# A change to a kernel

A Trainium2 kernel in raw Bass. Each change is traced through the code before it is run; then its result is given, and at the end why.

## The inputs

From the reference program:

~~~python
kernel_name = 'mk_adaln_attn_ffn_d1_seqx_r4_3b4c06'
~~~

The reference program's inputs, by name, type and shape:

~~~text
x: float32 [32, 64, 1024]
itok_B_0_2: int32 [32]
itok_B_0_7: int32 [32]
L0_cond_W: float32 [1024, 1024]
L0_cond_lora_A: float32 [5, 1024, 32]
L0_cond_lora_B_w: float32 [1024, 32]
L0_attn_w_qkv: float32 [1536, 1024]
L0_attn_b_qkv: float32 [1536]
L0_attn_w_o: float32 [1024, 1024]
L0_attn_b_o: float32 [1024]
L0_cond2_W: float32 [1024, 1024]
L0_cond2_Wr: float32 [8, 1024]
L0_cond2_A: float32 [8, 16, 1024]
L0_cond2_B: float32 [8, 1024, 16]
L0_ffn_W_base: float32 [1024, 1024]
L0_ffn_b_base: float32 [1024]
L0_ffn_W_router: float32 [8, 1024]
L0_ffn_A: float32 [8, 16, 1024]
L0_ffn_B: float32 [8, 1024, 16]
~~~

## The kernel

This version passes the check below. Parts that the changes do not touch are left out, as marked.

~~~python
import numpy as np
import concourse.bass as bass
from concourse import mybir
from collections import namedtuple
from contextlib import ExitStack
F32 = mybir.dt.float32
F32R = mybir.dt.float32r
BF16 = mybir.dt.bfloat16
I32 = mybir.dt.int32
ALU = mybir.AluOpType
ACT = mybir.ActivationFunctionType
AX = mybir.AxisListType
P = 128
BATCH, SEQ, D = 32, 64, 1024
TOK = BATCH * SEQ
UNITS = TOK // P
BPU = P // SEQ
KT = D // P
HEADS, KVH, HD = 32, 8, 32
GRP = HEADS // KVH
QUADS = KVH // 4
QKV = (HEADS + 2 * KVH) * HD
QK = (HEADS + KVH) * HD
BANK = 512
NCH = QKV // BANK
LAB, LR = 5, 32
EXP, ER = 8, 16
ERS = EXP * ER
GATED = EXP + ERS
FOUT = D + GATED
FCOLS = FOUT + GATED
FCH = 256
SCALE = float(HD) ** -0.5
LORA_SCALE = 0.5
MOE_SCALE = 2.0
LANG_BIAS = 5.0
HALF = KT // 2
def need(engine, semaphore, value):
    if isinstance(value, int) and value <= 0:
        return
    engine.wait_ge(semaphore, value)
Programs = namedtuple("Programs", "sync scalar gpsimd vector tensor")
def build(nc, a):
    with ExitStack() as ctx:
        names = {}
        def sem(name):
            if name not in names:
                names[name] = ctx.enter_context(nc.semaphore(name))
            return names[name]
        a = dict(a, attn=nc.dram_tensor("attn_scratch", (UNITS, P, KT * P), F32, kind="Internal").ap())
        psum = ctx.enter_context(nc.psum_tensor("psum", [P, 8, BANK], F32))
        with ExitStack() as shared:
            _, lb1_h = (shared.enter_context(nc.sbuf_tensor(n, shape, dt)) for n, shape, dt in (
                ("slots_0_1", [P, 2, D], F32), ("lb_h", [P, KT, P], F32R)))
        ring = ctx.enter_context(nc.sbuf_tensor("ring", [P, 4, D], F32))
        with ExitStack() as shared:
            _, x1, x1_out, a_raw, index = (shared.enter_context(nc.sbuf_tensor(n, shape, dt)) for n, shape, dt in (
                ("x_place", [P, 2, D], F32), ("x1", [P, D], F32), ("x1_out", [P, D], F32),
                ("a_raw", [P, BPU, KT, LR], F32), ("index", [1, BATCH], I32)))
# ... lines 60 to 71 stand in the diff
        with nc.Block() as block:
            @block.sync
            def _(sp):
                for stage in (folding1, attend, folding2, forward):
                    stage.sync(sp)
            @block.scalar
            def _(act):
                for stage in (folding1, attend, folding2, forward):
                    stage.scalar(act)
            @block.gpsimd
            def _(pool):
                for stage in (folding1, attend, folding2, forward):
                    stage.gpsimd(pool)
            @block.vector
            def _(dve):
                for stage in (folding1, attend, folding2, forward):
                    stage.vector(dve)
            @block.tensor
            def _(pe):
                for stage in (folding1, attend, folding2, forward):
                    stage.tensor(pe)
def halves(c, b):
    flat = c[:, b, :, :].rearrange("p k c -> p (k c)")
    return flat[:, 0:D], flat[:, D:2 * D]
def by_tile(flat):
    return flat.rearrange("p (k t) -> p k t", k=KT)
class Fold:
    TILES = KT + 1
# ... lines 100 to 112 stand in the diff
        self.lb_raw = ring[:, 3, 0:KT * self.lr].rearrange("p (k r) -> p k r", k=KT)
        self.lb_loaded, self.lb_high, self.lb_low = sem(f"{tag}_lb_loaded"), sem(f"{tag}_lb_high"), sem(f"{tag}_lb_low")
        self.w_loaded = [sem(f"{tag}_w_loaded{k}") for k in range(KT)]
        self.w_high, self.w_low = sem(f"{tag}_w_high"), sem(f"{tag}_w_low")
        self.chunk_loaded = [sem(f"{tag}_chunk_loaded{h}") for h in range(2)]
        self.chunk_high, self.chunk_low = sem(f"{tag}_chunk_high"), sem(f"{tag}_chunk_low")
        self.done = sem(f"{tag}_tile_done")
        self.w_free = sem(f"{tag}_w_free")
        self.out_high, self.out_low = sem(f"{tag}_out_high"), sem(f"{tag}_out_low")
    def later_chunks(self, engine, step):
        pairs = (self.chunks - 2) // 2
        if pairs > 1:
            with engine.Fori(0, pairs) as j:
                step(j, 1, FCH, False)
                step(j + 1, 0, FCH, False)
        for ch in range(2 * pairs + 1 if pairs > 1 else 1, self.chunks):
            last = ch == self.chunks - 1
            step(ch // 2, ch % 2, self.last_width if last else FCH, last)
    def buffer(self, e):
        return (e + self.odd) % 2
    def half(self, h):
        return slice(h * HALF, (h + 1) * HALF)
    def raw_chunk(self, h):
# ... lines 136 to 141 stand in the diff
        sp.dma_start(self.raw_chunk(h), self.c_dram[bass.ds(ch, 1), :, self.half(h), :].rearrange("o p k c -> (o p) k c")).then_inc(self.chunk_loaded[h], 16)
    def load_next_chunk(self, sp, ch):
        for h in range(2):
            sp.wait_ge(self.chunk_low, 2 * ch - 1 + h)
            self.load_chunk(sp, ch, h)
    def load_w(self, sp, k):
        sp.dma_start(self.w_raw[k], self.w_dram[:, k, :]).then_inc(self.w_loaded[k], 16)
    def load_lora(self, sp):
        sp.dma_start(self.lb_raw, self.lb_dram).then_inc(self.lb_loaded, 16)
    def high_half(self, act, ch, e, h):
        act.wait_ge(self.chunk_loaded[h], 16 * (ch + 1))
        act.activation(self.c_h[:, self.buffer(e), self.half(h), :], self.raw_chunk(h), ACT.Copy).then_inc(self.chunk_high, 1)
    def high_chunk(self, act, ch, e):
        for h in range(2):
            self.high_half(act, ch, e, h)
    def high_w(self, act, k):
        act.wait_ge(self.w_loaded[k], 16)
        act.activation(self.w_h[:, k, :], self.w_raw[k], ACT.Copy).then_inc(self.w_high, 1)
    def high_lora(self, act):
        act.wait_ge(self.lb_loaded, 16)
        act.wait_ge(self.w_low, KT)
        for r in range(0, self.high_cols, self.lr):
            last = act.activation(self.lb_h[:, :, r:r + self.lr], self.lb_raw, ACT.Copy)
        last.then_inc(self.lb_high, 1)
# ... lines 166 to 171 stand in the diff
            if self.FIRST <= i < KT:
                act.wait_ge(self.out_low, i - self.FIRST + 1)
            self.high_out(act, i, 0, 0, FCH, self.first_ps(i))
    def high_later(self, act, beside_last, before_end=None):
        def step(j, e, width, last):
            ch = 2 * j + e
# ... lines 178 to 185 stand in the diff
                    else:
                        self.high_chunk(act, ch + 1, 1 - e)
        self.later_chunks(act, step)
    def low_half(self, dve, ch, e, h):
        dve.wait_ge(self.chunk_high, 2 * ch + h + 1)
        high = self.c_h[:, self.buffer(e), self.half(h), :]
        dve.tensor_tensor(self.c_l[:, self.buffer(e), self.half(h), :], self.raw_chunk(h), high.bitcast(F32), ALU.subtract).then_inc(self.chunk_low, 1)
    def low_chunk(self, dve, ch, e):
        for h in range(2):
            self.low_half(dve, ch, e, h)
    def low_lora(self, dve):
        dve.wait_ge(self.lb_high, 1)
        high = self.lb_h[:, :, 0:self.lr].bitcast(F32)
        if self.narrow:
            dve.tensor_copy(self.lb_l[:, :, 0:self.high_cols], self.lb_h[:, :, 0:self.high_cols].bitcast(F32))
            dve.memset(self.lb_l[:, :, self.high_cols:P].bitcast(F32), 0.0)
            low = self.lb_h[:, :, self.high_cols:P]
        else:
            low = self.lb_l[:, :, :]
        dve.tensor_tensor(low, self.lb_raw, high, ALU.subtract).then_inc(self.lb_low, 1)
    def low_out(self, dve, i, j, e, width, src):
        pairs = [(self.out_l(i, j, e, width), self.out_h(i, j, e, width), src)] if i < KT else self.lora_l(j, e, width, src)
        for lo, hi, part in pairs:
            last = dve.tensor_tensor(lo, part, hi.bitcast(F32), ALU.subtract)
        last.then_inc(self.out_low, 1)
    def low_first(self, dve):
        for i in range(self.TILES):
            dve.wait_ge(self.out_high, i + 1)
            self.low_out(dve, i, 0, 0, FCH, self.first_ps(i))
    def low_later(self, dve, before_end=None):
        def step(j, e, width, last):
            ch = 2 * j + e
# ... lines 218 to 247 stand in the diff
            self.products(pe, self.first_ps(KT), KT, k, 0, FCH, k == 0)
    def later(self, pe):
        def step(j, e, width, last):
            ch = 2 * j + e
            for g in range(0, self.TILES, self.GROUP):
                for k in range(KT):
                    if g == 0 and k % HALF == 0:
                        pe.wait_ge(self.chunk_low, 2 * ch + k // HALF + 1)
# ... lines 256 to 266 stand in the diff
        w_raw = [raw[:, k, :] for k in range(KT)]
    chunks = QKV // FCH
    p1_h, p1_l = sb("p1_h", [P, chunks - 1, KT, FCH]), sb("p1_l", [P, chunks - 1, KT, FCH])
    end_h, end_l = sb("end_h", [P, KT, FCH + BPU * LR]), sb("end_l", [P, KT, FCH + BPU * LR])
    pb = sb("pb", [P, QKV])
    with ExitStack() as st:
        w_h, w_l = sb("w_h", [P, KT, D], stack=st), sb("w_l", [P, KT, D], stack=st)
        lb_l = sb("lb_l", [P, KT, P], stack=st)
    def part(p1, end):
        def columns(i, j, e, w):
            if isinstance(j, int) and 2 * j + e == chunks - 1:
                return end[:, i, 0:w]
            return p1[:, bass.ds(2 * j + e, 1), i, :].rearrange("p o c -> p (o c)")
        return columns
    def up(j, e, w):
        return pb[:, bass.ds((2 * j + e) * FCH, w)]
    def low_rows(j, e, w, src):
# ... lines 284 to 290 stand in the diff
def folding_qkv(fold, begin_next):
    def sync(sp):
        for k in range(KT):
            if k < 2:
                fold.load_chunk(sp, 0, k)
            fold.load_w(sp, k)
        fold.load_lora(sp)
        def step(j, e, width, last):
            fold.load_next_chunk(sp, 2 * j + e)
        fold.later_chunks(sp, step)
    def scalar(act):
        for k in range(KT):
            if k < 2:
                fold.high_half(act, 0, 0, k)
            fold.high_w(act, k)
        fold.high_chunk(act, 1, 1)
        fold.high_lora(act)
        fold.high_first(act)
        fold.high_later(act, begin_next)
    def gpsimd(pool):
        pass
    def vector(dve):
        for k in range(KT):
            if k < 2:
                fold.low_half(dve, 0, 0, k)
            fold.low_w(dve, k)
        fold.low_chunk(dve, 1, 1)
        fold.low_lora(dve)
        fold.low_first(dve)
        fold.low_later(dve)
    def tensor(pe):
        for k in range(KT):
            fold.first(pe, k)
        fold.first_lora(pe)
        fold.later(pe)
    return Programs(sync, scalar, gpsimd, vector, tensor)
def load_unit(sp, sem, a, ring, u, half):
    cols = slice(half * HALF * P, (half + 1) * HALF * P)
    sp.dma_start(ring[:, 3, cols], a["x_t"][bass.ds(u, 1), :, half * HALF:(half + 1) * HALF, :]
                 .rearrange("o p k t -> (o p) (k t)")).then_inc(sem(f"x_in{half}"), 16)
def attention(nc, a, sem, keep, psum, ring, c_h, c_l, a_raw, index, fold1, fold2):
    def sb(name, shape, dt=F32):
        return keep.enter_context(nc.sbuf_tensor(name, shape, dt))
    w_h, w_l, pb = fold1.weights_h, fold1.weights_l, fold1.pb
    x_raw = by_tile(ring[:, 3, :])
    x_h, x_l = (by_tile(part) for part in halves(c_h, 0))
    a_h, a_l = (w[1][:, :, FCH:FCH + BPU * LR] for w in (w_h, w_l))
# ... lines 338 to 341 left out
    NH = HEADS + KVH
# ... lines 343 to 352 left out
    attn = ring[:, 2, :].rearrange("p (k b t) -> p k b t", k=KT, b=BPU)
# ... lines 354 to 359 left out
    out = [psum[:, n, :].rearrange("p (o c) -> p o c", o=2) for n in range(2)] + [psum[:, 2, 0:FCH], psum[:, 3, 0:FCH]]
    down_ps = psum[:, 3, FCH:FCH + BPU * LR]
    s_ps, t_ps = psum[:, 4:6, :], psum[:, 6:8, :]
# ... lines 363 to 376 left out
        sem(n) for n in ("s_done", "s_max", "s_sub", "s_exp", "s_sum", "s_inv", "s_norm"))
# ... lines 378 to 389 left out
    TURNS = [(0, ["k0", "k1", 0, 1]), (1, [2, 3, 4, 5]), (0, [6, 7])]
# ... lines 391 to 400 left out
    def sync(sp):
        def load_x(u):
            for half in range(2):
                need(sp, x_low, 2 * u + half - 1)
                load_unit(sp, sem, a, ring, u, half)
# ... lines 406 to 410 left out
        def step(u, main, score, value, nxt):
# ... lines 412 to 419 left out
            if score and not main:
# ... lines 421 to 425 left out
                sp.wait_ge(fold2.w_low, fold2.early)
# ... lines 427 to 432 left out
        sp.wait_ge(fold1.lb_low, 1)
        for half in range(2):
            load_unit(sp, sem, a, ring, 0, half)
        sp.wait_ge(fold1.done, fold1.TILES * (fold1.chunks - 1))
# ... lines 437 to 439 left out
        sp.wait_ge(fold1.done, fold1.TILES * fold1.chunks)
        for dst, src in consts:
            sp.dma_start(dst, src).then_inc(const_in, 16)
# ... lines 443 to 446 left out
    def high_x(act, u, half):
        act.wait_ge(x_in[half], 16 * (u + 1))
        need(act, half_done, 2 * u + half - 1)
        act.activation(x_h[:, ks(half), :], x_raw[:, ks(half), :], ACT.Copy).then_inc(x_high, 1)
    def high_a(act, u):
        act.wait_ge(a_in, 32 * (u + 1))
        need(act, low_done, u)
        act.activation(a_h[:, :, :].rearrange("p k (b r) -> p b k r", b=BPU), a_raw[:, :, :, :], ACT.Copy).then_inc(a_high, 1)
# ... lines 455 to 458 left out
    def scalar(act):
        def queries(v, turn, at, n0, n1):
            return act.activation(q_h[:, :, n0:n1, :].rearrange("p b n t -> p n b t"), q_ps(turn, at, n1 - n0), ACT.Copy)
        def values_out(w, b):
# ... lines 463 to 465 left out
            act.activation(attn[:, :, b, :], s_ps[:, b, :].rearrange("p (k t) -> p k t", k=KT), ACT.Copy).then_inc(pv_out, 1)
        def probs_high(w, b):
            act.wait_ge(pt_done, 2 * w + b + 1)
            act.activation(pt_h[:, :, :, :, :].rearrange("p q j g t -> p q (j g t)"), t_ps[:, :, :], ACT.Copy).then_inc(pt_high, 1)
        def exp_scores(v, b, sums):
            act.wait_ge(s_sub, 2 * v + b + 1)
            if sums:
                for g in range(2):
                    for c in range(KVH):
                        last = act.activation(prob[:, 0, g, c, :], prob[:, 0, g, c, :], ACT.Exp, scale=SCALE, accum_out=ssum[:, 0, g, c:c + 1])
            else:
                last = act.activation(prob[:, b, :, :, :], prob[:, b, :, :, :], ACT.Exp, scale=SCALE)
            last.then_inc(s_exp, 1)
        def step(u, main, score, value, nxt):
# ... lines 480 to 482 left out
            if score:
                act.wait_ge(qkv_out, v + 1)
                act.activation(v_hl[:, 0, :, :, :, :].rearrange("p q j h d -> p (q j h d)"), qkv[:, QK:QKV], ACT.Copy).then_inc(v_high, 1)
# ... lines 486 to 499 left out
            if score:
                act.wait_ge(qk_t, 3 * v + 1)
                need(act, k_low, v)
                act.activation(keys[:, :], t_ps[:, 0, 0:QUADS * P], ACT.Copy).then_inc(k_out, 1)
# ... lines 504 to 507 left out
                for c in range(4):
                    act.activation(k_h[:, :, :, c, :].rearrange("p q b t -> p (q b) t"), k_tiles(), ACT.Copy, scale=hmask[:, c:c + 1]).then_inc(k_high, 1)
# ... lines 510 to 514 left out
                for b in range(BPU):
                    for h in range(2):
                        last = act.activation(diag(vb_h, b, h), v_hl[b * SEQ:(b + 1) * SEQ, 0, :, :, h, :].bitcast(F32), ACT.Copy)
                last.then_inc(vb_high, 1)
# ... lines 519 to 530 left out
            if main:
                act.wait_ge(low_done, u + 1)
                for b in range(BPU):
                    rows = slice(b * SEQ, (b + 1) * SEQ)
                    last = act.activation(low4[rows, :, :], down_ps[rows, b * LR:(b + 1) * LR].unsqueeze(1).to_broadcast([SEQ, 4, LR]), ACT.Copy, scale=LORA_SCALE)
                last.then_inc(low_copied, 1)
                act.wait_ge(low_t, u + 1)
                act.activation(lows[:, :], low_ps, ACT.Copy).then_inc(low_high, 1)
# ... lines 539 to 541 left out
            elif main:
# ... lines 543 to 545 left out
        act.activation(mask_r[:, :], mask_f[:, 0:BANK], ACT.Copy)
        act.activation(mask_l[:, :], mask_f[:, BANK:BANK + P], ACT.Copy).then_inc(mask_ready, 1)
        fold2.high_chunk(act, 0, 0)
        steps(act, step)
    def gpsimd(pool):
# ... lines 551 to 562 left out
        def step(u, main, score, value, nxt):
            v = u - 1
            if score:
# ... lines 566 to 568 left out
                pool.tensor_tensor(roped[:, :, :, 1], roped[:, :, :, 1], rot_t[:, 1, :, :], ALU.add).then_inc(rotated, 1)
# ... lines 570 to 581 left out
        pool.wait_ge(fold1.done, fold1.TILES * fold1.chunks)
# ... lines 583 to 585 left out
    def vector(dve):
        def rotate(v, part):
            pairs = qkv[:, 0:QK].rearrange("p (h i two) -> p h i two", i=HD // 2, two=2)
            for n, (dst, table) in enumerate(((roped[:, :, :, part], (cos, sin)[part]), (rot_t[:, part, :, :], (sin, cos)[part]))):
                last = dve.tensor_tensor(dst, pairs[:, :, :, n], table[:, :].unsqueeze(1).to_broadcast([P, NH, HD // 2]), ALU.mult)
            last.then_inc((rot_re, rot_im)[part], 1)
# ... lines 592 to 602 left out
        def inverse_sum(v, b, summed=False):
            dve.wait_ge(s_exp, 2 * v + b + 1)
            if not summed:
                dve.tensor_reduce(row(ssum, b), flat(b), AX.X, ALU.add).then_inc(s_sum, 1)
                dve.wait_ge(s_sum, UNITS + b if isinstance(v, int) and v == UNITS - 1 else v + 1)
            dve.reciprocal(row(sinv, b), row(ssum, b)).then_inc(s_inv, 1)
        def step(u, main, score, value, nxt):
# ... lines 610 to 637 left out
            if score:
# ... lines 639 to 642 left out
                for c in range(4):
                    dve.wait_ge(k_high, 4 * v + c + 1)
                    last = dve.scalar_tensor_tensor(k_l[:, :, :, c, :].rearrange("p q b t -> p (q b) t"), k_tiles(), hmask[:, c:c + 1],
                                                    k_h[:, :, :, c, :].bitcast(F32).rearrange("p q b t -> p (q b) t"), ALU.mult, ALU.subtract)
                last.then_inc(k_low, 1)
# ... lines 648 to 652 left out
                for b in range(BPU):
                    for h in range(2):
                        last = dve.tensor_copy(diag(vb_l, b, h), v_hl[b * SEQ:(b + 1) * SEQ, 1, :, :, h, :].bitcast(F32))
                last.then_inc(vb_low, 1)
# ... lines 657 to 675 left out
            if main:
# ... lines 677 to 684 left out
                for n in range(NCH):
                    to, bias = (t[:, n * BANK:(n + 1) * BANK].rearrange("p (o c) -> p o c", o=2) for t in (qkv, b_bc))
                    dve.tensor_tensor(to, out[n] if n < NCH - 1 else psum[:, 2:4, 0:FCH], bias, ALU.add).then_inc(bank_out if n < NCH - 1 else qkv_out, 1)
        fold2.low_chunk(dve, 0, 0)
        steps(dve, step)
    def tensor(pe):
        PASSES = ((x_h, w_h), (x_h, w_l), (x_l, w_h))
        def moving(w, n, k):
            chunks, end = w
            return chunks[:, 2 * n:2 * n + 2, k, :] if n < 2 else chunks[:, 4, k, :] if n == 2 else end[:, k, :]
        def parts(k):
# ... lines 696 to 702 left out
        def project(u, k, part):
# ... lines 704 to 707 left out
            if isinstance(u, int) and u == 0 and part == 0:
                pe.wait_ge(fold1.out_low, (fold1.chunks - 1) * fold1.TILES + max(k + 1, 2 * fold1.GROUP))
            for n, p in parts(k)[part]:
                first = k == 0 and p == 0
                if first and n < NCH - 1:
                    need(pe, bank_out, (NCH - 1) * (u - 1) + n + 1)
                elif first:
                    need(pe, qkv_out, u)
                to = out[n] if n < 3 else psum[:, 3, 0:FCH + BPU * LR]
                sx, w = PASSES[p]
                mm = pe.matmul(to, sx[:, k, :], moving(w, n, k), start=first, stop=False, skip_group_check=True)
                if k == KT - 1 and n == 3 and p == len(PASSES) - 1:
                    mm.then_inc(low_done, 1)
            if k == KT - 1 and part == 0:
                transpose_down(u)
            if k % HALF == HALF - 1 and part == len(PASSES) - 1:
                mm.then_inc(half_done, 1)
        def transpose_qk(v, turns):
# ... lines 726 to 729 left out
            for turn in turns:
                to, tiles = TURNS[turn]
                if turn == 2:
                    pe.wait_ge(qk_low, 3 * v + 1)
                for at, n in enumerate(tiles):
                    col = (QUADS * GRP + int(n[1]) if isinstance(n, str) else n) * P
                    mm = pe.transpose(t_ps[:, to, at * P:(at + 1) * P], flat[:, col:col + P], ident[:, :])
                mm.then_inc(qk_t, 1)
        def scores(v, b):
# ... lines 739 to 744 left out
            for g in range(2):
                pe.matmul(s_ps[:, g, :], mask_l[:, :], mask_r[:, :], start=True, stop=False)
                for q in range(QUADS):
                    o = s_ps[:, g, q * 4 * SEQ:(q + 1) * 4 * SEQ]
                    cols = slice(q * GRP + 2 * g, q * GRP + 2 * g + 2)
                    for n, (qq, kk) in enumerate(((q_h, k_h), (q_h, k_l), (q_l, k_h))):
                        mm = pe.matmul(o, qq[:, b, cols, :].rearrange("p g t -> p (g t)"), kk[:, q, b, :, :].rearrange("p c t -> p (c t)"),
                                       start=False, stop=q == QUADS - 1 and n == 2)
            mm.then_inc(s_done, 1)
        def transpose_p(v, b):
# ... lines 755 to 757 left out
            for q in range(QUADS):
                for j in range(2):
                    for g in range(2):
                        at = (j * 2 + g) * P
                        c = q * 4 + j * 2
                        mm = pe.transpose(t_ps[:, q, at:at + P], prob[:, b, g, c:c + 2, :].rearrange("p c k -> p (c k)"), ident[:, :])
            mm.then_inc(pt_done, 1)
        def attend(v, b):
# ... lines 766 to 771 left out
            for q in range(QUADS):
                for j in range(2):
                    for vv, pp in ((vb_h, pt_h), (vb_h, pt_l), (vb_l, pt_h)):
                        mm = pe.matmul(s_ps[:, b, q * 4 * SEQ:(q + 1) * 4 * SEQ], vv[:, b, q, j, :, :].rearrange("p c d -> p (c d)"),
                                       pp[:, q, j, :, :].rearrange("p g t -> p (g t)"), start=n % 6 == 0, stop=n % 6 == 5)
                        n += 1
            mm.then_inc(pv_done, 1)
        def transpose_down(u):
            if isinstance(u, int) and u == 0:
                pe.wait_ge(const_in, 16 * len(consts))
                pe.wait_ge(mask_ready, 1)
                pe.wait_ge(fold1.out_low, fold1.chunks * fold1.TILES)
            pe.wait_ge(low_copied, u + 1)
            pe.transpose(low_ps, low4[:, :, :].rearrange("p n r -> p (n r)"), ident[:, :]).then_inc(low_t, 1)
        def up(u):
            pe.wait_ge(low_ready, u + 1)
            for n in range(4):
                cols = pb[:, n * BANK:(n + 1) * BANK].rearrange("p (o c) -> p o c", o=2) if n < 2 else pb[:, (n + 2) * FCH:(n + 3) * FCH]
                mm = pe.matmul(out[n], lows[:, :], cols, start=False, stop=True, skip_group_check=True)
            mm.then_inc(qkv_done, 1)
        BESIDE = {(0, 0): [(transpose_p, 2, 0)], (1, 0): [(attend, 2, 0), (transpose_p, 2, 1)],
                  (2, 1): [(attend, 2, 1), (transpose_qk, 1, (0, 1))], (3, 1): [(transpose_qk, 1, (2,))],
                  (4, 0): [(scores, 1, 0)], (5, 1): [(scores, 1, 1)]}
        def last_values():
            v = UNITS - 1
            transpose_p(v, 0)
            fold2.first(pe, KT - 2)
            attend(v, 0)
            fold2.first(pe, KT - 1)
            transpose_p(v, 1)
            pe.wait_ge(pv_out, 2 * v + 1)
            fold2.first_lora(pe)
            attend(v, 1)
        def step(u, main, score, value, nxt):
            if not main and not score:
                last_values()
                return
            for k in range(KT):
                for part in range(3):
                    for what, back, which in BESIDE.get((k, part), []):
                        if (back == 1 and score) or (back == 2 and value):
                            what(u - back, which)
                    if main:
                        project(u, k, part)
                if not main and k < KT - 2:
                    if k == 0:
                        pe.wait_ge(qkv_out, UNITS)
                    fold2.first(pe, k)
            if main:
                up(u)
# ... lines 822 to 828 stand in the diff
    with nc.sbuf_tensor("w2_raw", [P, KT - len(early), D], F32) as raw:
        w_raw = early + [raw[:, k, :] for k in range(KT - len(early))]
# ... lines 831 to 845 stand in the diff
    def sync(sp):
        def step(j, e, width, last):
            if j > 0:
                fold.load_next_chunk(sp, 2 * j + e)
        fold.later_chunks(sp, step)
    def scalar(act):
        fold.high_first(act)
        fold.high_later(act, begin_next, lambda: first_weights[0](act))
    def gpsimd(pool):
        pass
    def vector(dve):
        fold.low_first(dve)
        fold.low_later(dve, lambda: first_weights[1](dve))
    def tensor(pe):
        fold.later(pe)
    return Programs(sync, scalar, gpsimd, vector, tensor)
WEIGHTS = KT + 3
def weight_slot(n):
    return (n % 4, n // 4 + 1) if n < KT else (2 + n % 2, KT // 4 + 1 + (n - KT) // 2)
def weight_piece(ring, wo_raw, a, n):
    at = weight_slot(n)[0]
    slot = wo_raw[:, at, :] if at < 2 else ring[:, at - 2, :]
    if n < KT:
        return slot, a["wo_t"][:, n, :]
    if n == WEIGHTS - 1:
        return slot, a["bf_up"]
    h = n - KT
    return (slot[:, 0:HALF * GATED].rearrange("p (k c) -> p k c", k=HALF), a["gate2_t"][:, h * HALF:(h + 1) * HALF, :])
def load_attn(sp, sem, a, ring, u, half):
    cols = slice(half * HALF * P, (half + 1) * HALF * P)
    sp.dma_start(ring[:, 3, cols], a["attn"][bass.ds(u, 1), :, cols].rearrange("o p c -> (o p) c")).then_inc(sem(f"at_in{half}"), 16)
def load_tokens(sp, sem, a, ring, u):
    sp.dma_start(ring[:, 2, :], a["x_tok"][bass.ds(u, 1), :, :].rearrange("o p d -> (o p) d")).then_inc(sem("xt_in"), 16)
def feed_forward(nc, a, sem, keep, psum, ring, c_h, c_l, wo_raw, x1, x1_out, fold2):
    def sb(name, shape, dt=F32):
        return keep.enter_context(nc.sbuf_tensor(name, shape, dt))
    used = [0]
    def take(*shape, dt=F32):
        at, used[0] = used[0], used[0] + int(np.prod(shape))
        assert used[0] <= fold2.spare.shape[1]
        flat = fold2.spare[:, at:used[0]]
        flat = flat if dt is F32 else flat.bitcast(dt)
        return flat if len(shape) == 1 else flat.rearrange("p (m n) -> p m n", m=shape[0])
    fr_h, fr_l, g_h, g_l = fold2.fr_h, fold2.fr_l, fold2.g_h, fold2.g_l
    wo_h, wo_l = fold2.w_h, fold2.w_l
    at_raw = by_tile(ring[:, 3, :])
    x_raw = ring[:, 2, :]
    at_h, at_l = (by_tile(part) for part in halves(c_h, 0))
    bf_h, bf_l = halves(c_l, 0)
    x1t_h, x1t_l = (by_tile(part) for part in halves(c_l, 1))
    bo_bc, bb_bc = take(D), take(D)
    ident = take(P)
    before = take(EXP, EXP)
# ... lines 899 to 903 left out
    top, total, share = sb("top", [P, 1]), sb("total", [P, 1]), sb("share", [P, 1])
    z = sb("z", [P, EXP, ER])
    zt_h, zt_l = fold2.lb_h[:, 0, :], fold2.lb_h[:, 1, :]
    w_ps = psum[:, 3:5, :]
    b_ps = psum[:, 0:3, :]
    x_ps = psum[:, 5:7, :]
    z_ps = psum[:, 7, :]
    consts_in = sem("consts4_in")
    w_in = [sem(f"w4_in{at}") for at in range(4)]
    w_high, w_low = sem("w4_high"), sem("w4_low")
# ... lines 914 to 921 left out
    FIRST = 4
# ... lines 923 to 936 left out
    def sync(sp):
        sp.wait_ge(fold2.lb_low, 1)
        for half in range(2):
            load_attn(sp, sem, a, ring, 0, half)
        load_tokens(sp, sem, a, ring, 0)
        sp.wait_ge(fold2.w_low, KT)
        for dst, src in consts:
            sp.dma_start(dst, src).then_inc(consts_in, 16)
        for n in range(WEIGHTS):
            at, times = weight_slot(n)
            if n < 2:
                sp.wait_ge(fold2.done, fold2.TILES * (fold2.chunks - 1))
            elif n < 4:
                sp.wait_ge(fold2.chunk_low, 2 * fold2.chunks - 3 + n)
            else:
                sp.wait_ge(w_low, n - 3 if n < KT else n - 1)
            dst, src = weight_piece(ring, wo_raw, a, n)
            sp.dma_start(dst, src).then_inc(w_in[at], 16)
        def step(u, main, gating, nxt):
            v = u - 1
            if nxt:
                for half in range(2):
                    sp.wait_ge(at_low, 2 * u + half + 1)
                    load_attn(sp, sem, a, ring, u + 1, half)
                sp.wait_ge(x1_ready, 2 * u + 2)
                load_tokens(sp, sem, a, ring, u + 1)
# ... lines 963 to 967 left out
    def high_attn(act, u, half):
        act.wait_ge(at_in[half], 16 * (u + 1))
        need(act, wo_done, 2 * u)
        act.activation(at_h[:, ks(half), :], at_raw[:, ks(half), :], ACT.Copy).then_inc(at_high, 1)
    def high_weight(act, n):
        at, times = weight_slot(n)
        act.wait_ge(w_in[at], 16 * times)
        act.activation(weights[n][0], weight_piece(ring, wo_raw, a, n)[0], ACT.Copy).then_inc(w_high, 1)
    def low_weight(dve, n):
        dve.wait_ge(w_high, n + 1)
        dve.tensor_tensor(weights[n][1], weight_piece(ring, wo_raw, a, n)[0], weights[n][0].bitcast(F32), ALU.subtract).then_inc(w_low, 1)
    def high_first(act):
        for n in range(FIRST):
            act.wait_ge(fold2.w_free, n + 1)
            high_weight(act, n)
    def low_first(dve):
        for n in range(FIRST):
# ... lines 985 to 988 left out
    def scalar(act):
        def gated(v, r):
# ... lines 991 to 993 left out
            act.activation(zt_h[:, :], z_ps[:, 0:P], ACT.Copy).then_inc(z_high, 1)
        def step(u, main, gating, nxt):
# ... lines 996 to 999 left out
            if main:
                for half in range(2):
                    act.wait_ge(x1_t, 2 * u + half + 1)
                    act.activation(x1t_h[:, ks(half), :].rearrange("p k t -> p (k t)"), x_ps[:, half, :], ACT.Copy).then_inc(x1_high, 1)
# ... lines 1004 to 1010 left out
        for n in range(FIRST, KT):
            high_weight(act, n)
        steps(act, step)
    def gpsimd(pool):
# ... lines 1015 to 1017 left out
        def bias_x(u):
            pool.wait_ge(x_in, 16 * (u + 1))
            pool.tensor_tensor(x_raw, x_raw, bo_bc[:, :], ALU.add).then_inc(x_bias, 1)
        def step(u, main, gating, nxt):
            if main:
                pool.wait_ge(x1_ready, 2 * u + 2)
                need(pool, out_stored, 16 * u)
                pool.tensor_tensor(x1_out[:, :], x1[:, :], bb_bc[:, :], ALU.add).then_inc(x1_biased, 1)
# ... lines 1026 to 1034 left out
    def vector(dve):
# ... lines 1036 to 1043 left out
        for n in range(FIRST, KT):
            low_weight(dve, n)
        def route(v, r):
# ... lines 1047 to 1052 left out
            at = r * GATED
            logits, down = b_ps[:, 2, at:at + EXP], b_ps[:, 2, at + EXP:at + GATED]
            if r == 0:
                dve.wait_ge(f_done, v + 1)
                link(dve.tensor_tensor(lg[:, :], logits, lang_bias[:, bass.ds(v, 1), :].rearrange("p o e -> p (o e)"), ALU.add))
# ... lines 1058 to 1067 left out
            link(dve.tensor_tensor(above[:, :, :], above[:, :, :], ties[:, :, :], ALU.add))
            link(dve.tensor_reduce(rank[:, :], above[:, :, :], AX.X, ALU.add))
            dve.wait_ge(route_exp, 2 * v + r + 1)
            link(dve.scalar_tensor_tensor(pick[:, :], rank[:, :], 1.5, ex[:, :], ALU.is_lt, ALU.mult))
            link(dve.tensor_reduce(total[:, :], pick[:, :], AX.X, ALU.add))
            link(dve.reciprocal(share[:, :], total[:, :]))
# ... lines 1074 to 1079 left out
        def residual(u, half):
# ... lines 1081 to 1086 left out
            dve.tensor_tensor(x1[:, cols], w_ps[:, half, :], x_raw[:, cols], ALU.add).then_inc(x1_ready, 1)
# ... lines 1088 to 1091 left out
        def step(u, main, gating, nxt):
# ... lines 1093 to 1104 left out
            if gating:
                dve.wait_ge(x1_biased, v + 1)
                for n in range(2):
                    cols = slice(n * BANK, (n + 1) * BANK)
                    dve.wait_ge(base_done, 2 * v + n + 1)
                    dve.tensor_tensor(x1_out[:, cols], b_ps[:, n, :], x1_out[:, cols], ALU.add).then_inc(out_ready, 1)
# ... lines 1111 to 1116 left out
    def tensor(pe):
        def project(u, n, k):
            if n == 0 and k % HALF == 0:
                pe.wait_ge(at_low, 2 * u + k // HALF + 1)
            if n == 0 and isinstance(u, int) and u == 0:
                pe.wait_ge(w_low, k + 1)
            if k == 0:
                need(pe, x1_ready, 2 * u - 1 + n)
            for s, w in ((at_h, wo_h), (at_h, wo_l), (at_l, wo_h)):
                mm = pe.matmul(w_ps[:, n, :], s[:, k, :], w[:, k, n * BANK:(n + 1) * BANK],
                               start=k == 0 and s is at_h and w is wo_h, stop=k == KT - 1 and s is at_l)
            if k == KT - 1:
                mm.then_inc(wo_done, 1)
# ... lines 1130 to 1133 left out
        def second_up(v):
            pe.wait_ge(z_low, 2 * v + 1)
            for n in (2, 0, 1):
                cols = slice(n * BANK, min((n + 1) * BANK, FOUT))
                o = b_ps[:, 2, GATED:2 * GATED] if n == 2 else b_ps[:, n, :]
                for s, w in ((zt_h, g_h), (zt_h, g_l), (zt_l, g_h)):
                    mm = pe.matmul(o, s[:, :], w[:, cols], start=False, stop=n == 2 and s is zt_l, skip_group_check=n == 2)
                if n == 2:
                    mm.then_inc(up_done, 1)
        def last_up(v):
            pe.wait_ge(z_low, 2 * v + 2)
            for n in range(2):
                for s, w in ((zt_h, bf_h), (zt_h, bf_l), (zt_l, bf_h)):
                    mm = pe.matmul(b_ps[:, n, :], s[:, :], w[:, n * BANK:(n + 1) * BANK], start=False, stop=s is zt_l)
                mm.then_inc(base_done, 1)
        def transpose_x1(u, half):
            pe.wait_ge(x1_ready, 2 * u + half + 1)
            need(pe, x1_low, 2 * u - 1 + half)
            for k in range(half * HALF, (half + 1) * HALF):
                at = (k % HALF) * P
                mm = pe.transpose(x_ps[:, half, at:at + P], x1[:, k * P:(k + 1) * P], ident[:, :])
            mm.then_inc(x1_t, 1)
        def forward(u):
            need(pe, route_step, 2 * u * ROUTE_STEPS)
            def piece(n, k):
                for s, w in ((x1t_h, fr_h), (x1t_h, fr_l), (x1t_l, fr_h)):
                    first = k == 0 and s is x1t_h and w is fr_h
                    if first and n < 2:
                        need(pe, out_ready, 2 * u - 1 + n)
                    cols = slice(n * BANK, min((n + 1) * BANK, FCOLS))
                    mm = pe.matmul(b_ps[:, n, 0:cols.stop - cols.start], s[:, k, :], w[:, k, cols],
                                   start=first, stop=n == 2 and k == KT - 1 and s is x1t_l)
                return mm
            for half in range(2):
                pe.wait_ge(x1_low, 2 * u + half + 1)
                if isinstance(u, int) and u == 0:
                    pe.wait_ge(w_low, KT + half + 1)
                for k in range(half * HALF, (half + 1) * HALF):
                    mm = piece(2, k)
                if half == 1:
                    mm.then_inc(f_done, 1)
# ... lines 1175 to 1177 left out
        def step(u, main, gating, nxt):
# ... lines 1179 to 1198 left out
            if main:
                transpose_x1(u, 1)
                if isinstance(u, int) and u == 0:
                    pe.wait_ge(fold2.out_low, fold2.chunks * fold2.TILES)
# ... lines 1203 to 1216 left out
def layout(x):
# ... lines 1218 to 1227 left out
    last = np.concatenate([x["L0_ffn_W_base"], x["L0_ffn_W_router"], x["L0_ffn_A"].reshape(ERS, D)])
    gate2 = np.concatenate([x["L0_cond2_Wr"], x["L0_cond2_A"].reshape(ERS, D)])
    last_t = by_k(last.T)
# ... lines 1231 to 1238 left out
    out = {
# ... lines 1240 to 1243 left out
        "w_cond": by_k(x["L0_cond_W"]),
        "wqkv_t": by_k(w_qkv.T).reshape(P, KT, QKV // FCH, FCH).transpose(2, 0, 1, 3),
        "b_qkv": b_qkv,
        "lora_a": x["L0_cond_lora_A"].reshape(LAB, KT, P, LR).transpose(0, 2, 1, 3),
        "lora_b": by_k(x["L0_cond_lora_B_w"]),
        "wo_t": by_k(heads_first(x["L0_attn_w_o"].T)),
        "b_o": x["L0_attn_b_o"],
        "w_2": by_k(x["L0_cond2_W"]),
        "b2_up": by_k(x["L0_cond2_B"].transpose(1, 0, 2).reshape(D, ERS)),
        "gate2_t": by_k(gate2.T),
        "last_t": np.pad(last_t, ((0, 0), (0, 0), (0, -FOUT % FCH))).reshape(P, KT, -1, FCH).transpose(2, 0, 1, 3),
# ... lines 1255 to 1266 left out
~~~

## The check

Each version is built for the chip and then run in the instruction-level simulator with its race detector on. The run must end, and the outputs must be finite and agree with the reference within bounds. A version can fail by a data race, a semaphore race, a deadlock, NaN or inf, wrong values, a read of memory that it has not written, or a refusal by the build. The simulator fills memory that was never written with NaN and refuses most reads of bytes that still belong to an earlier tile.

## Change 1, to the kernel above

~~~diff
--- before.py
+++ after.py
@@ -60,12 +60,13 @@
         with ExitStack() as shared:
             _, wo_raw = (shared.enter_context(nc.sbuf_tensor(n, shape, F32)) for n, shape in (
                 ("c_h_place", [P, 4, D]), ("wo_raw", [P, 2, D])))
-        c_h, c_l = (ctx.enter_context(nc.sbuf_tensor(n, [P, 2, KT, FCH], F32R)) for n in ("c_h", "c_l"))
+        c = ctx.enter_context(nc.sbuf_tensor("c_high_low", [P, 2, 2, KT, FCH], F32R))
+        c_h, c_l = c[:, 0, :, :, :], c[:, 1, :, :, :]
         with ExitStack() as second:
-            fold2 = fold_ffn(nc, a, sem, second, psum, ring, c_h, c_l, wo_raw)
+            fold2 = fold_ffn(nc, a, sem, second, psum, ring, c, wo_raw)
             forward, begin_forward, first_weights = feed_forward(nc, a, sem, second, psum, ring, c_h, c_l, wo_raw, x1, x1_out, fold2)
         with ExitStack() as first:
-            fold1 = fold_qkv(nc, a, sem, first, psum, ring, c_h, c_l, lb1_h)
+            fold1 = fold_qkv(nc, a, sem, first, psum, ring, c, lb1_h)
             attend, begin_attend = attention(nc, a, sem, first, psum, ring, c_h, c_l, a_raw, index, fold1, fold2)
         folding1 = folding_qkv(fold1, begin_attend)
         folding2 = folding_ffn(fold2, begin_forward, first_weights)
@@ -100,13 +101,14 @@
     GROUP = 3
     SETS = ((0, 1, 2), (5, 6, 7))
     FIRST = 4
-    def __init__(self, sem, tag, psum, ring, c_h, c_l, odd, w_dram, c_dram, lb_dram, last_width,
-                 w_raw, w_h, w_l, lb_h, lb_l, out_h, out_l, lora_h, lora_l):
-        self.psum, self.ring, self.c_h, self.c_l, self.odd = psum, ring, c_h, c_l, odd
+    def __init__(self, sem, tag, psum, ring, c, odd, w_dram, c_dram, lb_dram, last_width,
+                 w_raw, w_h, w_l, lb_h, lb_l, out_h, out_l, lora_h, lora_l, sums=None):
+        self.psum, self.ring, self.c, self.c_h, self.c_l, self.odd = psum, ring, c, c[:, 0, :, :, :], c[:, 1, :, :, :], odd
         self.w_dram, self.c_dram, self.lb_dram, self.last_width = w_dram, c_dram, lb_dram, last_width
         self.w_raw, self.w_h, self.w_l, self.lb_h, self.lb_l = w_raw, w_h, w_l, lb_h, lb_l
         self.out_h, self.out_l, self.lora_h, self.lora_l = out_h, out_l, lora_h, lora_l
         self.chunks = c_dram.shape[0]
+        self.sums, self.copied, self.summed = sums, sem(f"{tag}_copied"), sem(f"{tag}_summed")
         self.lr = lb_dram.shape[2]
         self.narrow = 4 * self.lr == P
         self.high_cols = 3 * self.lr if self.narrow else P
@@ -136,6 +138,8 @@
         return self.ring[:, h, :].rearrange("p (k c) -> p k c", k=HALF)
     def first_ps(self, i):
         return self.psum[:, i % self.FIRST, i // self.FIRST * FCH:(i // self.FIRST + 1) * FCH] if i < KT else self.psum[:, self.FIRST, 0:FCH]
+    def tile(self, e, i, width, last):
+        return self.sums[:, i % self.GROUP, 0:width] if last and self.sums is not None else self.tile_ps(e, i, width)
     def tile_ps(self, e, i, width):
         return self.psum[:, self.SETS[(e + i // self.GROUP) % 2][i % self.GROUP], 0:width]
     def load_chunk(self, sp, ch, h):
@@ -166,6 +170,11 @@
     def high_out(self, act, i, j, e, width, src):
         dst = self.out_h(i, j, e, width) if i < KT else self.lora_h(j, e, width)
         act.activation(dst, src, ACT.Copy).then_inc(self.out_high, 1)
+    def copy_side(self, act, ch, e, i, width):
+        act.wait_ge(self.done, ch * self.TILES + i + 1)
+        if i >= self.GROUP:
+            act.wait_ge(self.out_low, ch * self.TILES + i + 1 - self.GROUP)
+        act.activation(self.sums[:, i % self.GROUP, 0:width], self.tile_ps(e, i, 2 * width)[:, width:2 * width], ACT.Copy).then_inc(self.copied, 1)
     def high_first(self, act):
         for i in range(self.TILES):
             act.wait_ge(self.done, i + 1 + (self.FIRST if i < self.FIRST else 0))
@@ -178,8 +187,14 @@
             for i in range(self.TILES):
                 if last and before_end and i == self.TILES - self.GROUP:
                     before_end()
-                act.wait_ge(self.done, ch * self.TILES + i + 1)
-                self.high_out(act, i, j, e, width, self.tile_ps(e, i, width))
+                if last and self.sums is not None:
+                    if i % self.GROUP == 0:
+                        for n in range(i, i + self.GROUP):
+                            self.copy_side(act, ch, e, n, width)
+                    act.wait_ge(self.summed, i + 1)
+                else:
+                    act.wait_ge(self.done, ch * self.TILES + i + 1)
+                self.high_out(act, i, j, e, width, self.tile(e, i, width, last))
                 if i == 0:
                     if last:
                         beside_last(act)
@@ -218,30 +233,48 @@
             for i in range(self.TILES):
                 if last and before_end and i == self.TILES - self.GROUP:
                     before_end()
+                if last and self.sums is not None and i % self.GROUP == 0:
+                    for n in range(i, i + self.GROUP):
+                        self.add_up(dve, e, n, width)
                 dve.wait_ge(self.out_high, ch * self.TILES + i + 1)
-                self.low_out(dve, i, j, e, width, self.tile_ps(e, i, width))
+                self.low_out(dve, i, j, e, width, self.tile(e, i, width, last))
                 if i == 0 and not last:
                     self.low_chunk(dve, ch + 1, 1 - e)
         self.later_chunks(dve, step)
+    def add_up(self, dve, e, i, width):
+        dve.wait_ge(self.copied, i + 1)
+        total = self.sums[:, i % self.GROUP, 0:width]
+        dve.tensor_tensor(total, self.tile_ps(e, i, width), total, ALU.add).then_inc(self.summed, 1)
     def low_w(self, dve, k):
         dve.wait_ge(self.w_high, k + 1)
         dve.tensor_tensor(self.w_l[:, k, :], self.w_raw[k], self.w_h[:, k, :].bitcast(F32), ALU.subtract).then_inc(self.w_low, 1)
-    def products(self, pe, out, i, k, e, width, start):
+    def products(self, pe, out, i, k, e, width, start, only=None, beside=False):
         cols = slice(i * P, (i + 1) * P)
         sh, sl = (self.w_h[:, k, cols], self.w_l[:, k, cols]) if i < KT else (self.lb_h[:, k, :], self.lb_l[:, k, :])
         ch, cl = (c[:, self.buffer(e), k, 0:width] for c in (self.c_h, self.c_l))
-        passes = ((sh, ch), (sl, cl)) if i == KT and self.narrow else ((sh, ch), (sh, cl), (sl, ch))
-        for n, (stationary, moving) in enumerate(passes):
-            mm = pe.matmul(out, stationary, moving, start=start and n == 0, stop=k == KT - 1 and n == len(passes) - 1, skip_group_check=True)
-        if k == KT - 1:
+        if beside:
+            both = self.c[:, :, self.buffer(e), k, 0:width]
+            passes = ((sh, both, out), (sl, ch, out[:, 0:width]))
+        elif i == KT and self.narrow:
+            passes = ((sh, ch, out), (sl, cl, out))
+        else:
+            passes = ((sh, ch, out), (sh, cl, out), (sl, ch, out))
+        for n in range(len(passes)) if only is None else (only,):
+            stationary, moving, to = passes[n]
+            mm = pe.matmul(to, stationary, moving, start=start and n == 0, stop=k == KT - 1 and n == len(passes) - 1, skip_group_check=True)
+        if k == KT - 1 and n == len(passes) - 1:
             mm.then_inc(self.done, 1)
         return mm
     def first(self, pe, k):
-        pe.wait_ge(self.w_low, k + 1)
         if k % HALF == 0:
             pe.wait_ge(self.chunk_low, k // HALF + 1)
-        for i in range(KT):
-            self.products(pe, self.first_ps(i), i, k, 0, FCH, k == 0 and i < self.FIRST)
+        for n in range(3):
+            if n == 0:
+                pe.wait_ge(self.w_high, k + 1)
+            elif n == 2:
+                pe.wait_ge(self.w_low, k + 1)
+            for i in range(KT):
+                self.products(pe, self.first_ps(i), i, k, 0, FCH, k == 0 and i < self.FIRST, n)
     def first_lora(self, pe):
         pe.wait_ge(self.lb_low, 1)
         for k in range(KT):
@@ -256,11 +289,12 @@
                     for i in range(g, g + self.GROUP):
                         if k == 0 and not (isinstance(ch, int) and ch == 1 and g == 0):
                             pe.wait_ge(self.out_low, ch * self.TILES + i + 1 - 2 * self.GROUP)
-                        mm = self.products(pe, self.tile_ps(e, i, width), i, k, e, width, k == 0)
+                        beside = last and self.sums is not None
+                        mm = self.products(pe, self.tile_ps(e, i, 2 * width if beside else width), i, k, e, width, k == 0, beside=beside)
                     if last and g + self.GROUP == self.TILES and k < KT - 1:
                         mm.then_inc(self.w_free, 1)
         self.later_chunks(pe, step)
-def fold_qkv(nc, a, sem, keep, psum, ring, c_h, c_l, lb_h):
+def fold_qkv(nc, a, sem, keep, psum, ring, c, lb_h):
     def sb(name, shape, dt=F32R, stack=keep):
         return stack.enter_context(nc.sbuf_tensor(name, shape, dt))
     with nc.sbuf_tensor("w_raw", [P, KT, D], F32) as raw:
@@ -284,7 +318,7 @@
         r = slice(LR, 2 * LR)
         out = up(j, e, w)[r]
         return [(out, out, src[r])]
-    fold = Fold(sem, "f1", psum, ring, c_h, c_l, 0, a["w_cond"], a["wqkv_t"], a["lora_b"], FCH,
+    fold = Fold(sem, "f1", psum, ring, c, 0, a["w_cond"], a["wqkv_t"], a["lora_b"], FCH,
                 w_raw, w_h, w_l, lb_h, lb_l, part(p1_h, end_h), part(p1_l, end_l), up, low_rows)
     fold.weights_h, fold.weights_l, fold.pb = (p1_h, end_h), (p1_l, end_l), pb
     return fold
@@ -822,7 +856,7 @@
         steps(pe, step)
         pe.wait_ge(pv_out, 2 * UNITS)
     return Programs(sync, scalar, gpsimd, vector, tensor), begin
-def fold_ffn(nc, a, sem, keep, psum, ring, c_h, c_l, wo_raw):
+def fold_ffn(nc, a, sem, keep, psum, ring, c, wo_raw):
     def sb(name, shape, dt=F32R):
         return keep.enter_context(nc.sbuf_tensor(name, shape, dt))
     early = [wo_raw[:, 1, :], ring[:, 0, :], ring[:, 1, :]]
@@ -831,15 +865,17 @@
     g_h, g_l = sb("g_h", [P, FOUT]), sb("g_l", [P, FOUT])
     lb_h, lb_l = sb("lb2_h", [P, KT, P]), sb("lb2_l", [P, KT, P])
     spare = sb("spare", [P, (KT - 1) * D - 2 * FOUT - 2 * KT * P], F32)
+    used = Fold.GROUP * GATED
+    sums, spare = spare[:, 0:used].rearrange("p (n c) -> p n c", c=GATED), spare[:, used:]
     w_h, w_l = sb("w2_h", [P, KT, D]), sb("w2_l", [P, KT, D])
     fr_h, fr_l = sb("fr_h", [P, KT, FCOLS]), sb("fr_l", [P, KT, FCOLS])
     def part(fr):
         return lambda i, j, e, w: fr[:, i, bass.ds((2 * j + e) * FCH, w)] if w == FCH else fr[:, i, FOUT:FCOLS]
     def up(g):
         return lambda j, e, w: g[:, bass.ds((2 * j + e) * FCH, w)]
-    fold = Fold(sem, "f2", psum, ring, c_h, c_l, 1, a["w_2"], a["last_t"], a["b2_up"], GATED,
+    fold = Fold(sem, "f2", psum, ring, c, 1, a["w_2"], a["last_t"], a["b2_up"], GATED,
                 w_raw, w_h, w_l, lb_h, lb_l, part(fr_h), part(fr_l), up(g_h),
-                lambda j, e, w, src: [(up(g_l)(j, e, w), up(g_h)(j, e, w), src)])
+                lambda j, e, w, src: [(up(g_l)(j, e, w), up(g_h)(j, e, w), src)], sums)
     fold.fr_h, fold.fr_l, fold.g_h, fold.g_l, fold.spare, fold.early = fr_h, fr_l, g_h, g_l, spare, len(early)
     return fold
 def folding_ffn(fold, begin_next, first_weights):
~~~

### Trace

1. The hunks, in order.
   - `c_h` and `c_l` become views of one tensor `c_high_low` [P,2,2,KT,FCH], F32R.
   - `Fold.__init__` takes `c` and `sums`, and adds semaphores `copied` and `summed`.
   - `tile` picks `sums` or PSUM.
   - `copy_side` (ACT) and `add_up` (DVE) are new and run in the last chunk.
   - `products` gains `only` and `beside`.
   - `first` runs pass by pass, waiting on `w_high` and then on `w_low`.
   - `later` asks for 2*width columns in the last chunk.
   - `fold_ffn` cuts 3*136 = 408 floats from `spare`. `fold_qkv` passes no `sums`.

2. Does the merged tensor move bytes? Formerly `c_h` held 2*8*256 = 4096 floats, exactly `c_h_place`, and `c_l` began where `wo_raw` begins. In the new tensor, index 0 of dim 1 covers floats 0..4095 and index 1 covers 4096..8191. `wo_raw` (2048 floats) still lies over `c_l` buffer 0. `halves(c_h, 0)` rearranges a [P,KT,FCH] slice as before. Nothing moves.

3. `first` at k=0: is PSUM accumulation intact? `first_ps(i)` is bank i%4, half i//4. Pass 0 runs i=0..7. Tiles 0..3 have `start`, each clearing its whole bank and writing columns 0:256. Tiles 4..7 have no `start`; they find clear bits in 256:512 and overwrite, as the Trainium skill's PSUM page describes for groups on disjoint columns of a bank. Passes 1 and 2 add, since `start and n == 0` is false. A middle trip, k=3, only adds. At k=7 only n=2 meets `n == len(passes) - 1`, so `done` rises once per tile, 1..8 in order. `high_first` waits for i+5 when i<4, so it reads a bank only after both halves are finished.

4. Is the weaker wait enough? Pass 0 reads `w_h[:, k]` and `c_h`; pass 1 reads `w_h` and `c_l`. `high_w` increments `w_high` on the ACT write that makes `w_h[:, k]`. `chunk_low` >= k//4+1 covers `c_l`, and `low_half` itself waited for `chunk_high`. Only pass 2 reads `w_l`, after `pe.wait_ge(self.w_low, k + 1)`. `low_w(k)` waits only for `w_high` k+1, so PE holding pass 0 blocks nobody.

5. Which chunk takes the new path? FOUT = 1024+136 = 1160, padded to 1280, gives 5 chunks. `pairs` = 1, so ch = 1..4 are static, and the last is j=2, e=0, width 136. Fold1 (6 chunks) has `sums` None and keeps its path, its Fori trips included. Fold2 has lr = 128, so it is not narrow, and tile 8 also has its full low part.

6. The arithmetic of `beside`. `both` = c[:, :, 1, k, 0:136] holds the high and low columns. Pass 0 writes sh*ch to columns 0:136 and sh*cl to 136:272. Pass 1 adds sl*ch to 0:136. With k=0 the start clears the bank, and the whole 272-column region is then written. 272 floats fit one 512-float bank and the moving limit. `copy_side` takes 136:272 and `add_up` adds 0:136, so all three products are in the sum. The side columns never see `stop`, but `last_mm` has no effect on the chip and the call has `skip_group_check=True`.

7. Is the matmul operand legal? The moving AP is [128,2,136] with a step of 4096 elements, which fits the 16-bit step, and partitions come from dim 0. The output AP is [128,272]: equal in count, different in rank. Printed code elsewhere gives both sides the same rank (`out[n]` with the rearranged `cols` in `up`). The Trainium skill does not say that ranks must agree, and the hardware has separate patterns per operand. The columns map in order. This remains a builder risk, not a shown fault.

8. Does `both` touch `wo_raw` while SP fills it? SP loads n<2 after `done` >= 36, during this chunk, into `c_l` buffer 0. `buffer(0)` = (0+1)%2 = 1, so both strips are in buffer 1. The pattern steps over buffer 0 without naming its bytes. `high_attn` writes `c_h` buffer 0, also not named.

9. Hand run of the last chunk, base 36.
   - ACT at i=0 copies tiles 0,1,2 after `done` 37,38,39, with `copied` 1..3.
   - DVE adds after `copied` 1..3, with `summed` 1..3.
   - ACT waits `summed` 1 and writes high 0 with `out_high` 37; DVE then makes low 0 with `out_low` 37.
   - At i=3, ACT copies tile 3 into slot 0 after `out_low` >= 36+3+1-3 = 37, tile 4 after 38, tile 5 after 39. DVE reaches those with only `out_high` 37..39, already issued. No cycle.
   - At i=6, tiles 6..8 wait for 40..42, the lows of tiles 3..5. The last `summed` is 9.

10. `before_end` at i=6 runs before the copies on ACT and before the sums on DVE. ACT waits `w_free` 1..4. PE raises those in group 6..8, whose k=0 waits are `out_low` 37..39, already met. DVE waits for `w_high` from that same ACT section. Both sides continue to tile 6. `w_free` is attached to the last matmul of tile 8 at each k < KT - 1; matmuls complete in order, so `w_h[:, n]` is no longer read when it is overwritten.

11. PSUM conflicts. The last chunk uses banks 0,1,2, then 5,6,7, then 0,1,2. `add_up(n)` follows `copied` n+1, so DVE and ACT never read the same tile together; ACT may then be at another bank. PE reuses bank 0 for tile 6 after `out_low` 37, which follows `summed` 1 and `copied` 1, so both reads are over. Tile 0 waits for 31, the low of chunk 3 tile 3, the former holder of bank 0.

12. `sums` hazards. High reads after `summed`; low reads after `out_high`, which is behind `summed`, so the same-engine read after write on DVE is covered by semaphores. Slot reuse waits for `out_low`. `add_up` has one PSUM input and one SBUF input, in place at identical addresses.

13. Who else owns those bytes? `w2_raw` spans floats 0..5119; `spare` starts at 2320+2048 = 4368, so `sums` (4368..4775) lies over raw piece 7. Its readers finished by `w_low` 8, which PE awaited before any later `done`, and `copy_side` waits for `done`. The constants loaded by SP are in the remainder, disjoint.

14. Does `spare` still suffice? It was 7168-2320-2048 = 2800 floats and is now 2392. Printed takes are 1024+1024+128+64 = 2240, leaving 152. Further takes may be in left-out lines 899 to 903, guarded by `assert used[0] <= fold2.spare.shape[1]`. That cannot be closed from the page.

15. Weighing: no printed line gives a race, cycle or wrong sum. The riskiest new access is the rewrite of a `sums` slot, closed by `act.wait_ge(self.out_low, ch * self.TILES + i + 1 - self.GROUP)`. What is left is a possible refusal by the build, from the unequal ranks in step 7 or the room in step 14. The forecast is a pass.

Verdict before the run: it passes the check (chance of passing: 70 in 100).

### Result

The version passed the check.

## Why change 1 passed

A near version was refused by the build:

~~~text
AssertionError: tensor_tensor: in0 and in1 cannot both be in PSUM; an instruction reads at most one non-scalar input from PSUM (copy one to SBUF first)
  line 235, in low_later: self.later_chunks(dve, step)
  line 132, in later_chunks: step(ch // 2, ch % 2, self.last_width if last else FCH, last)
  line 230, in step: self.add_up(dve, ch, e, n, width)
  line 241, in add_up: dve.tensor_tensor(self.sums[:, i % self.GROUP, 0:width], parts[:, 0:width], parts[:, width:2 * width], ALU.add).then_inc(self.summed, 1)
~~~

From that version to this one (the hunks that bear on the fault; one other is left out):

~~~diff
--- before.py
+++ after.py
@@ -171,4 +171,9 @@
         dst = self.out_h(i, j, e, width) if i < KT else self.lora_h(j, e, width)
         act.activation(dst, src, ACT.Copy).then_inc(self.out_high, 1)
+    def copy_side(self, act, ch, e, i, width):
+        act.wait_ge(self.done, ch * self.TILES + i + 1)
+        if i >= self.GROUP:
+            act.wait_ge(self.out_low, ch * self.TILES + i + 1 - self.GROUP)
+        act.activation(self.sums[:, i % self.GROUP, 0:width], self.tile_ps(e, i, 2 * width)[:, width:2 * width], ACT.Copy).then_inc(self.copied, 1)
     def high_first(self, act):
         for i in range(self.TILES):
@@ -184,4 +189,7 @@
                     before_end()
                 if last and self.sums is not None:
+                    if i % self.GROUP == 0:
+                        for n in range(i, i + self.GROUP):
+                            self.copy_side(act, ch, e, n, width)
                     act.wait_ge(self.summed, i + 1)
                 else:
@@ -228,5 +236,5 @@
                 if last and self.sums is not None and i % self.GROUP == 0:
                     for n in range(i, i + self.GROUP):
-                        self.add_up(dve, ch, e, n, width)
+                        self.add_up(dve, e, n, width)
                 dve.wait_ge(self.out_high, ch * self.TILES + i + 1)
                 self.low_out(dve, i, j, e, width, self.tile(e, i, width, last))
@@ -234,10 +242,8 @@
                     self.low_chunk(dve, ch + 1, 1 - e)
         self.later_chunks(dve, step)
-    def add_up(self, dve, ch, e, i, width):
-        dve.wait_ge(self.done, ch * self.TILES + i + 1)
-        if i >= self.GROUP:
-            dve.wait_ge(self.out_low, ch * self.TILES + i + 1 - self.GROUP)
-        parts = self.tile_ps(e, i, 2 * width)
-        dve.tensor_tensor(self.sums[:, i % self.GROUP, 0:width], parts[:, 0:width], parts[:, width:2 * width], ALU.add).then_inc(self.summed, 1)
+    def add_up(self, dve, e, i, width):
+        dve.wait_ge(self.copied, i + 1)
+        total = self.sums[:, i % self.GROUP, 0:width]
+        dve.tensor_tensor(total, self.tile_ps(e, i, width), total, ALU.add).then_inc(self.summed, 1)
     def low_w(self, dve, k):
         dve.wait_ge(self.w_high, k + 1)
~~~

It holds because each VectorE `tensor_tensor` in the last chunk of fold2 has at most one tensor input in PSUM. `beside` leaves a tile's result in two strips of one bank: `sh*ch + sl*ch` in columns 0:136 and `sh*cl` in 136:272. They still have to be added.

The near version gave `parts[:, 0:width]` and `parts[:, width:2 * width]` to one add. The message names exactly that: "in0 and in1 cannot both be in PSUM". The rule comes from the message and also from the Trainium skill's "PSUM — Partial Sum Buffer", which says that a second PSUM input is read as zeros, with no error. On a chip the near version would thus drop `sh*cl` (not run).

Here `copy_side` lets ScalarE move the side strip into `sums`, and `add_up` reads `self.tile_ps(e, i, width)` and `total`, which is SBUF. The extra hand-over is ordered by `dve.wait_ge(self.copied, i + 1)` before the add, `act.wait_ge(self.summed, i + 1)` before the high part, and `out_low` >= 37 before tile 3 reuses slot 0. Group by group, ACT issues highs 0..2 after the first three copies, so DVE can finish lows 0..2 and the `out_low` waits for tiles 3..5 are met. No cycle forms.

The trace in hindsight. The forecast was right. Step 12 decided it: "`add_up` has one PSUM input and one SBUF input", the very point on which the near version was refused. Steps 6, 9 and 11 close the sum, the wait counts and the bank reuse; 36, 37..39, 31 and 272 recount correctly. The pass settles two doubts as far as build and simulator go: the unequal ranks of `both` and its output in step 7 were accepted, and the assertion on `spare` in step 14 held. Step 14 rested on left-out lines 899 to 903; the printed takes make 2240 of 2392 floats. Step 7's opinion about the builder was a guess until this run.

To carry over. When a change splits a matmul result into two PSUM strips to be added later, check that the VectorE add takes at most one tensor input from PSUM, and that the copy of the other strip is ordered before the add and before its slot is reused.
